# A change to a kernel

A Trainium2 kernel in Tile for eight cores. Each change is traced through the code before it is run; then its result is given, and at the end why.

## The inputs

From the reference program:

~~~python
kernel_name = 'mk_hybrid_d1_jaxref_r8_31123a'
~~~

The reference program's inputs, by name, type and shape, before any split over the cores:

~~~text
L0_attn_a_x: bfloat16 [8, 1024, 128]
L0_attn_a_Wqkv: bfloat16 [384, 128]
L0_attn_a_bqkv: bfloat16 [384]
L0_attn_a_gq: bfloat16 [128]
L0_attn_a_gk: bfloat16 [128]
L0_attn_a_Wout: bfloat16 [128, 128]
L0_attn_a_bout: bfloat16 [128]
L0_attn_a_gout: bfloat16 [128]
L0_attn_b_time_decay: bfloat16 [128]
L0_attn_b_time_first: bfloat16 [128]
L0_attn_b_time_mix_k: bfloat16 [1, 1, 128]
L0_attn_b_time_mix_v: bfloat16 [1, 1, 128]
L0_attn_b_time_mix_r: bfloat16 [1, 1, 128]
L0_attn_b_Wk: bfloat16 [128, 128]
L0_attn_b_Wv: bfloat16 [128, 128]
L0_attn_b_Wr: bfloat16 [128, 128]
L0_attn_b_Wo: bfloat16 [128, 128]
L0_ffn_Wr: bfloat16 [8, 128]
L0_ffn_br: bfloat16 [8]
L0_ffn_Wl1: bfloat16 [8, 128, 512]
L0_ffn_bl1: bfloat16 [8, 512]
L0_ffn_Wl2: bfloat16 [8, 256, 128]
L0_ffn_bl2: bfloat16 [8, 128]
L0_ffn_biases_N: bfloat16 [8]
~~~

## The kernel

This version passes the check below.

~~~python
import math
import numpy as np
import concourse.bass as bass
import concourse.tile as tile
from concourse import mybir
FP = mybir.dt.float32
BF = mybir.dt.bfloat16
HF = mybir.dt.float16
ALU = mybir.AluOpType
ACT = mybir.ActivationFunctionType
AX = mybir.AxisListType
PS = bass.MemoryType.PSUM
ET = mybir.EngineType
T = 1024
D = 128
CH = 256
NC = T // CH
NE = 8
LN_EPS = 1e-5
RMS_EPS = 1.1920929e-07
EPS_LIN = 1e-6
def input_shard_spec():
    return {"L0_attn_a_x": (("core_a", "core_b", "hbm"), None, None)}
def _tables():
    inv = 1.0 / 10000.0 ** (np.arange(0, 8, 2, dtype=np.float32) / 8.0)
    fr = np.outer(np.arange(T, dtype=np.float32), inv)
    cos8 = np.repeat(np.cos(fr), 2, axis=1)
    sin8 = np.repeat(np.sin(fr), 2, axis=1)
    sin8[:, 0::2] *= -1.0
    order = np.arange(T).reshape(NC, 128, 2).transpose(0, 2, 1).reshape(T)
    cos8, sin8 = cos8[order], sin8[order]
    cosT = np.tile(cos8.T, (16, 1))
    sinT = np.tile(sin8.T, (16, 1))
    tm = np.concatenate([cos8, sin8], axis=1).reshape(8, 128, 16).transpose(1, 0, 2).reshape(128, 128)
    ident = np.eye(128)
    bm = np.kron(np.eye(16), np.ones((8, 8)))
    early = np.concatenate([ident, tm], axis=1).astype(np.float16)
    late = np.concatenate([cosT, sinT, bm], axis=1).astype(np.float16)
    return early, late
def kernel(tc, ins, outs):
    nc = tc.nc
    g = {k[3:]: h[tuple(slice(None) for _ in h.shape)] for k, h in ins.items()}
    out = outs[0]
    early_np, late_np = _tables()
    c_early = nc.inline_tensor(early_np, name="earlyc")
    c_late = nc.inline_tensor(late_np, name="latec")
    from contextlib import ExitStack
    es = ExitStack()
    with es:
        cp = es.enter_context(tc.tile_pool(name="const", bufs=1))
        wp = es.enter_context(tc.tile_pool(name="work", bufs=2))
        pf = es.enter_context(tc.tile_pool(name="psumf", bufs=4, space=PS))
        pg = es.enter_context(tc.tile_pool(name="psumg", bufs=3, space=PS))
        py = es.enter_context(tc.tile_pool(name="psumy", bufs=1, space=PS))
        es.enter_context(tc.manual_schedule(engines={ET.Activation}))
        def psf(shape, name, dt=FP):
            return pf.tile(shape, dt, name=name, tag="f")
        def psg(shape, name, dt=FP):
            return pg.tile(shape, dt, name=name, tag="g")
        v, s, p, te, sy = nc.vector, nc.scalar, nc.gpsimd, nc.tensor, nc.sync
        def act(o, i, f, **kw):
            return s.activation(o, i, f, **kw)
        def tt(o, a, b, op, e=None):
            return (e or v).tensor_tensor(o, a, b, op)
        x_tm = cp.tile([128, 8, 128], BF, name="x_tm")
        xr = g["attn_a_x"][0].rearrange("(c p t) d -> p c (t d)", p=128, t=2)
        xv = x_tm[:].rearrange("p (c t) d -> p c (t d)", t=2)
        wq_n = cp.tile([128, 3, 128], BF, name="wq_n")
        early = cp.tile([128, 256], HF, name="early")
        gcol = cp.tile([128, 8], BF, name="gcol")
        bq_n = cp.tile([128, 3], BF, name="bq_n")
        late = cp.tile([128, 2 * T + 128], HF, name="late")
        sy.dma_start(xv[:, 0:2, :], xr[:, 0:2, :])
        s.dma_start(wq_n[:], g["attn_a_Wqkv"][:, :].rearrange("(j o) d -> o j d", o=128))
        sy.dma_start(early[:], c_early[:, :])
        s.dma_start(bq_n[:], g["attn_a_bqkv"].rearrange("(j o) -> o j", o=128))
        def col(e, j, vec):
            e.dma_start(gcol[:, j:j + 1], vec.rearrange("(p o) -> p o", o=1))
        col(s, 0, g["attn_a_gq"])
        col(sy, 1, g["attn_a_gk"])
        sy.dma_start(xv[:, 2:4, :], xr[:, 2:4, :])
        s.preload_act_table_set("natural_log_exp_and_others")
        sy.dma_start(late[:], c_late[:, :])
        wo_n = cp.tile([128, 128], BF, name="wo_n")
        brow = cp.tile([1, 2, 128], BF, name="brow")
        col(sy, 2, g["attn_a_gout"])
        sy.dma_start(wo_n[:], g["attn_a_Wout"][:, :])
        sy.dma_start(brow[:, 0, :], g["attn_a_bout"].rearrange("(o d) -> o d", o=1))
        sy.dma_start(brow[:, 1, :], g["attn_a_gout"].rearrange("(o d) -> o d", o=1))
        w1r = cp.tile([128, NE, 512], BF, name="w1r")
        w1b = cp.tile([128, NE, 512], BF, name="w1b")
        wl1 = g["ffn_Wl1"]
        for h in range(2):
            q = slice(4 * h, 4 * h + 4)
            sy.dma_start(w1r[:, q, :], wl1[q, :, :].rearrange("n d h -> d n h"))
            sy.dma_start(w1b[:, q, :], wl1[q, 127, :].partition_broadcast(128))
        wr_n = cp.tile([NE, 128], BF, name="wr_n")
        sy.dma_start(wr_n[:], g["ffn_Wr"][:, :])
        br_n = cp.tile([NE, 1], BF, name="br_n")
        sy.dma_start(br_n[:], g["ffn_br"].rearrange("(n o) -> n o", o=1))
        bN_bc = cp.tile([128, NE], BF, name="bN_bc")
        sy.dma_start(bN_bc[:], g["ffn_biases_N"].partition_broadcast(128))
        w2 = cp.tile([128, NE, 2, 128], BF, name="w2")
        sy.dma_start(w2[:], g["ffn_Wl2"][:, :, :].rearrange("n (k p) d -> p n k d", p=128))
        bl2 = cp.tile([NE, 128], BF, name="bl2")
        sy.dma_start(bl2[:], g["ffn_bl2"][:, :])
        wrk_n = cp.tile([128, 4, 128], BF, name="wrk_n")
        for j, nm in enumerate(("Wk", "Wv", "Wr", "Wo")):
            sy.dma_start(wrk_n[:, j, :], g["attn_b_" + nm][:, :])
        col(sy, 3, g["attn_b_time_decay"])
        col(sy, 4, g["attn_b_time_first"])
        col(sy, 5, g["attn_b_time_mix_k"][0, 0])
        col(sy, 6, g["attn_b_time_mix_v"][0, 0])
        col(sy, 7, g["attn_b_time_mix_r"][0, 0])
        identh = early[:, 0:128]
        tm = early[:, 128:256].rearrange("p (i e) -> p i e", e=16)
        cosT, sinT, bmask = late[:, 0:T], late[:, T:2 * T], late[:, 2 * T:]
        bc1 = cp.tile([128, 4], FP, name="bc1")
        for j, val in enumerate((LN_EPS, RMS_EPS, math.log(EPS_LIN), -0.5)):
            p.memset(bc1[:, j:j + 1], val)
        lneps, rmseps, lnel, nhalf = bc1[:, 0:1], bc1[:, 1:2], bc1[:, 2:3], bc1[:, 3:4]
        ones_r = cp.tile([1, 128], HF, name="ones_r")
        p.memset(ones_r[:], 1.0)
        mean_c = cp.tile([128, 1], HF, name="mean_c")
        p.memset(mean_c[:], 1.0 / 128.0)
        xsT = cp.tile([128, T + 1], HF, name="xsT")
        p.memset(xsT[:, 0:1], 0.0)
        PP = cp.tile([128, T + 1], FP, name="PPs")
        AA = cp.tile([128, T + 1], FP, name="AAs")
        BB = cp.tile([128, T + 1], FP, name="BBs")
        p.memset(PP[:, 0:1], -1e38)
        p.memset(AA[:, 0:1], 0.0)
        p.memset(BB[:, 0:1], 0.0)
        def rsqrt_act(o, i, scale, eps, n):
            t = wp.tile([128, n], FP, name="rst")
            act(t[:], i, ACT.Ln, scale=scale, bias=eps)
            act(o, t[:], ACT.Exp, scale=-0.5)
        def layernorm(xt, nt, ones, use_act, name):
            st = wp.tile([128, nt, 6], FP, name="bst" + name)
            mv = wp.tile([128, nt, 2], FP, name="bmv" + name)
            for t in range(nt):
                v.bn_stats(st[:, t, :], xt[:, t, :])
            for t in range(nt):
                v.bn_aggr(mv[:, t, :], st[:, t, :])
            rs = wp.tile([128, nt], FP, name="lrs" + name)
            if use_act:
                rsqrt_act(rs[:], mv[:, :, 1], 1.0, lneps, nt)
            else:
                ve = wp.tile([128, nt], FP, name="lve" + name)
                v.tensor_scalar(ve[:], mv[:, :, 1], LN_EPS, None, ALU.add)
                p.tensor_tensor(rs[:], ve[:], nhalf.to_broadcast([128, nt]), ALU.pow)
            xn = wp.tile([128, nt, 128], HF, name="xn" + name)
            w = 127 if ones else 128
            if ones:
                p.memset(xn[:, :, 127:128], 1.0)
            for t in range(nt):
                v.tensor_scalar(xn[:, t, 0:w], xt[:, t, 0:w], mv[:, t, 0:1], rs[:, t:t + 1], ALU.subtract, ALU.mult)
            return xn
        wq_m = cp.tile([128, 3, 128], HF, name="wq_m")
        tt(wq_m[:], wq_n[:], wq_n[:, :, 127:128].to_broadcast([128, 3, 128]), ALU.subtract)
        v.tensor_copy(wq_m[:, :, 127], bq_n[:])
        gcf = cp.tile([128, 8], FP, name="gcf")
        v.tensor_copy(gcf[:, 0:2], gcol[:, 0:2])
        wq_s = cp.tile([128, 2, 128], HF, name="wq_s")
        for j in range(2):
            v.tensor_scalar(wq_s[:, j, :], wq_m[:, j, :], gcf[:, j:j + 1], None, ALU.mult)
        wqT = cp.tile([128, 7, 128], HF, name="wqT")
        pw = psg([128, 5, 128], "pw", HF)
        for j in range(2):
            te.transpose(pw[:, j, :], wq_s[:, j, :], identh)
        for j in range(3):
            te.transpose(pw[:, 2 + j, :], wq_m[:, j, :], identh)
        pw4 = pw[:].rearrange("p j (i two) -> p j i two", two=2)
        wq4 = wqT[:].rearrange("p j (i two) -> p j i two", two=2)
        v.tensor_copy(wqT[:, 0:4:2, :], pw[:, 0:2, :])
        v.tensor_copy(wqT[:, 4:7, :], pw[:, 2:5, :])
        for h in range(2):
            act(wq4[:, 1:4:2, :, h], pw4[:, 0:2, :, 1 - h], ACT.Copy)
        qf = cp.tile([128, T], HF, name="qf")
        eps_row = cp.tile([1, T], HF, name="eps_row")
        psvk = py.tile([128, 129], FP, name="psvk", tag="y")
        xnA = [layernorm(x_tm[:, 4 * c:4 * c + 4, :], 4, True, True, "A") for c in range(2)]
        def attn1(c):
            cs = slice(c * 512, (c + 1) * 512)
            ts = slice(c * 4, (c + 1) * 4)
            pt = psg([128, 4, 128], "ptA", HF)
            for t in range(4):
                te.transpose(pt[:, t, :], xnA[c][:, t, :], identh)
            xT = wp.tile([128, 512], HF, name="xTa")
            act(xT[:], pt[:].rearrange("p a b -> p (a b)"), ACT.Copy)
            pku = psf([128, 4, 128], "pku")
            pk = psf([128, 4, 128], "pk")
            pkr = psf([128, 4, 128], "pkr")
            pv = psf([128, 4, 128], "pv")
            for o, j in ((pku, 5), (pk, 2), (pkr, 3), (pv, 6)):
                for t in range(4):
                    te.matmul(o[:, t, :], xT[:, t * 128:(t + 1) * 128], wqT[:, j, :], start=True, stop=True)
            pq = psg([128, 512], "pq")
            pqr = psg([128, 512], "pqr")
            pqu = psg([128, 512], "pqu")
            te.matmul(pqu[:], wqT[:, 4, :], xT[:], start=True, stop=True)
            te.matmul(pq[:], wqT[:, 0, :], xT[:], start=True, stop=True)
            te.matmul(pqr[:], wqT[:, 1, :], xT[:], start=True, stop=True)
            ssq = wp.tile([128, 4], FP, name="ssq")
            for t in range(4):
                junk = wp.tile([128, 128], BF, name="junk")
                act(junk[:], pku[:, t, :], ACT.Square, accum_out=ssq[:, t:t + 1])
            rk = wp.tile([128, 4], FP, name="rk")
            rsqrt_act(rk[:], ssq[:], 1.0 / 128.0, rmseps, 4)
            qsq = wp.tile([128, 512], HF, name="qsq")
            act(qsq[:], pqu[:], ACT.Square)
            k1 = wp.tile([128, 4, 128], HF, name="k1")
            k2 = wp.tile([128, 4, 128], HF, name="k2")
            for t in range(4):
                for o, i, e in ((k1, pk, 0), (k2, pkr, 8)):
                    tt(o[:, t, :].rearrange("p (h e) -> p h e", e=8), i[:, t, :].rearrange("p (h e) -> p h e", e=8),
                       tm[:, c * 4 + t:c * 4 + t + 1, e:e + 8].to_broadcast([128, 16, 8]), ALU.mult)
            kf = wp.tile([128, 4, 128], HF, name="kf")
            tt(k1[:], k1[:], k2[:], ALU.add)
            v.tensor_scalar(kf[:], k1[:], 0.0, None, ALU.max)
            vv = wp.tile([128, 4, 129], HF, name="vv")
            for t in range(4):
                act(vv[:, t, 0:128], pv[:, t, :], ACT.Copy, scale=rk[:, t:t + 1])
            v.tensor_copy(vv[:, :, 128], rk[:])
            for t in range(4):
                te.matmul(psvk[:], kf[:, t, :], vv[:, t, :], start=(c == 0 and t == 0), stop=(c == 1 and t == 3))
            q1 = wp.tile([128, 512], HF, name="q1")
            q2 = wp.tile([128, 512], HF, name="q2")
            tt(q1[:], pq[:], cosT[:, cs], ALU.mult)
            tt(q2[:], pqr[:], sinT[:, cs], ALU.mult)
            tt(q1[:], q1[:], q2[:], ALU.add)
            v.tensor_scalar(qf[:, cs], q1[:], 0.0, None, ALU.max)
            pms = psg([1, 512], "pms")
            te.matmul(pms[:], mean_c[:], qsq[:], start=True, stop=True)
            lnm = wp.tile([1, 512], FP, name="lnm")
            act(lnm[:], pms[:], ACT.Ln, bias=rmseps[0:1, :])
            act(eps_row[:, cs], lnm[:], ACT.Exp, scale=0.5, bias=lnel[0:1, :])
        attn1(0)
        attn1(1)
        v.tensor_copy(gcf[:, 2:3], gcol[:, 2:3])
        wo2 = cp.tile([128, 2, 128], HF, name="wo2")
        v.tensor_scalar(wo2[:, 1, :], wo_n[:], gcf[:, 2:3], None, ALU.mult)
        v.tensor_copy(wo2[:, 0, :], wo_n[:])
        pw = psg([128, 2, 128], "pwo", HF)
        te.transpose(pw[:, 0, :], wo2[:, 0, :], identh)
        te.transpose(pw[:, 1, :], wo2[:, 1, :], identh)
        woT = cp.tile([128, 2, 128], HF, name="woT")
        v.tensor_copy(woT[:], pw[:])
        brow2 = cp.tile([1, 2, 128], HF, name="brow2")
        v.tensor_copy(brow2[:, 0, :], brow[:, 0, :])
        v.tensor_mul(brow2[:, 1, :], brow[:, 0, :], brow[:, 1, :])
        wr_m = cp.tile([NE, 128], FP, name="wr_m")
        v.tensor_scalar(wr_m[:], wr_n[:], wr_n[:, 127:128], None, ALU.subtract)
        v.tensor_copy(wr_m[:, 127:128], br_n[:])
        identf = cp.tile([NE, NE], FP, name="identf")
        v.tensor_copy(identf[:], identh[0:NE, 0:NE])
        pwr = psg([128, NE], "pwr")
        te.transpose(pwr[:], wr_m[:], identf[:])
        wrT = cp.tile([128, 2, NE], HF, name="wrT")
        v.tensor_copy(wrT[:, 0, :], pwr[:])
        tt(wrT[:, 1, :], pwr[:], wrT[:, 0, :], ALU.subtract)
        Mb = cp.tile([128, 128], BF, name="Mb")
        Db = cp.tile([128, 128], BF, name="Db")
        ks = cp.tile([128, 1], FP, name="ks")
        tt(Mb[:], psvk[:, 0:128], bmask, ALU.mult)
        v.tensor_copy(ks[:], psvk[:, 128:129])
        v.tensor_scalar(Db[:], bmask, ks[:], None, ALU.mult)
        x1 = cp.tile([128, 8, 128], FP, name="x1")
        x2 = cp.tile([128, 8, 128], FP, name="x2")
        x3 = cp.tile([128, 8, 128], FP, name="x3")
        def attn2(c):
            cs = slice(c * 512, (c + 1) * 512)
            pN = psf([128, 512], "pN")
            pD = psf([128, 512], "pD")
            te.matmul(pD[:], Db[:], qf[:, cs], start=True, stop=False)
            te.matmul(pD[:], ones_r[:], eps_row[:, cs], start=False, stop=True)
            te.matmul(pN[:], Mb[:], qf[:, cs], start=True, stop=True)
            lnd = wp.tile([128, 512], FP, name="lnd")
            act(lnd[:], pD[:], ACT.Ln)
            rd = wp.tile([128, 512], FP, name="rd")
            act(rd[:], lnd[:], ACT.Exp, scale=-1.0)
            aT = wp.tile([128, 512], HF, name="aT")
            tt(aT[:], pN[:], rd[:], ALU.mult)
            po = psg([128, 4, 128], "po")
            pog = psg([128, 4, 128], "pog")
            for t in range(4):
                lt = aT[:, t * 128:(t + 1) * 128]
                te.matmul(po[:, t, :], lt, woT[:, 0, :], start=True, stop=False)
                te.matmul(po[:, t, :], ones_r[:], brow2[:, 0, :], start=False, stop=True)
                te.matmul(pog[:, t, :], lt, woT[:, 1, :], start=True, stop=False)
                te.matmul(pog[:, t, :], ones_r[:], brow2[:, 1, :], start=False, stop=True)
            ssq = wp.tile([128, 4], FP, name="ssq")
            for t in range(4):
                junk = wp.tile([128, 128], BF, name="junk")
                act(junk[:], po[:, t, :], ACT.Square, accum_out=ssq[:, t:t + 1])
            ro = wp.tile([128, 4], FP, name="ro")
            rsqrt_act(ro[:], ssq[:], 1.0 / 128.0, rmseps, 4)
            for t in range(4):
                i = c * 4 + t
                v.scalar_tensor_tensor(x1[:, i, :], pog[:, t, :], ro[:, t:t + 1], x_tm[:, i, :], ALU.mult, ALU.add)
        ew_dram = nc.dram_tensor("ew_dram", [8, NE, CH], HF)
        fstate = {}
        def ffn_pre(xin, c, idx, use_act=False):
            xt = xin[:, 2 * c:2 * c + 2, :]
            xn = layernorm(xt, 2, True, use_act, "F")
            yield
            pt = psg([128, 2, 128], "ptF", HF)
            for t in range(2):
                te.transpose(pt[:, t, :], xn[:, t, :], identh)
            xT = wp.tile([128, CH], HF, name="xTf", bufs=3)
            act(xT[:], pt[:].rearrange("p a b -> p (a b)"), ACT.Copy)
            yield
            psS = psg([128, 2, NE], "psS")
            for t in range(2):
                for h in range(2):
                    te.matmul(psS[:, t, :], xT[:, t * 128:(t + 1) * 128], wrT[:, h, :], start=(h == 0), stop=(h == 1))
            sh = [128, 2, NE]
            bc = lambda a: a.rearrange("p (t o) -> p t o", o=1).to_broadcast(sh)
            sel = wp.tile(sh, FP, name="sel")
            m8 = wp.tile(sh, FP, name="m8")
            ew = wp.tile(sh, HF, name="ew")
            tt(sel[:], psS[:], bN_bc[:].rearrange("p (o n) -> p o n", o=1).to_broadcast(sh), ALU.add)
            for t in range(2):
                v.max(m8[:, t, :], sel[:, t, :])
            yield
            mk = wp.tile(sh, FP, name="mk")
            ms = wp.tile(sh, FP, name="ms")
            S = wp.tile([128, 2], FP, name="Ssum")
            for t in range(2):
                v.tensor_scalar(mk[:, t, :], sel[:, t, :], m8[:, t, 1:2], 0.5, ALU.is_ge, ALU.mult)
            tt(ms[:], psS[:], mk[:], ALU.mult)
            v.tensor_reduce(S[:], ms[:], AX.X, ALU.add)
            d = wp.tile(sh, FP, name="dsc")
            tt(d[:], psS[:], bc(S[:]), ALU.subtract)
            yield
            if use_act:
                tt(d[:], d[:], mk[:], ALU.mult)
                act(d[:], d[:], ACT.Exp, scale=-4.0)
                v.tensor_scalar(d[:], d[:], 1.0, None, ALU.add)
                v.reciprocal(d[:], d[:])
                v.scalar_tensor_tensor(ew[:], d[:], 2.0, mk[:], ALU.mult, ALU.mult)
            else:
                act(d[:], d[:], ACT.Tanh)
                v.scalar_tensor_tensor(ew[:], d[:], 1.0, mk[:], ALU.add, ALU.mult)
            yield
            pe = psg([NE, 2, 128], "pe", HF)
            for t in range(2):
                te.transpose(pe[:, t, :], ew[:, t, :], identh)
            ewT = wp.tile([NE, CH], HF, name="ewT", bufs=3)
            v.tensor_copy(ewT[:], pe[:].rearrange("p a b -> p (a b)"))
            ewb = wp.tile([128, NE, CH], HF, name="ewb", bufs=3)
            sy.dma_start(ew_dram[idx], ewT[:])
            sy.dma_start(ewb[:], ew_dram[idx].partition_broadcast(128))
            yield
            xs = wp.tile([128, NE, CH], HF, name="xs", bufs=3)
            xb = lambda n: xT[:].rearrange("p (o k) -> p o k", o=1).to_broadcast([128, n, CH])
            tt(xs[:, 0:2, :], ewb[:, 0:2, :], xb(2), ALU.mult)
            for n in range(2, NE, 2):
                tt(xs[:, n:n + 2, :], ewb[:, n:n + 2, :], xb(2), ALU.mult, p)
            fstate[idx] = (xT, ewT, xs)
            yield
        def ffn_main(xin, dst, c, idx):
            xT, ewT, xs = fstate.pop(idx)
            psy = py.tile([128, 2, 128], FP, name="psy", tag="y")
            def second(n, hh):
                if n == 0:
                    for t in range(2):
                        te.matmul(psy[:, t, :], ewT[:, t * 128:(t + 1) * 128], bl2[:], start=(t == 0), stop=False)
                for hb in range(2):
                    for t in range(2):
                        te.matmul(psy[:, t, :], hh[:, hb, t * 128:(t + 1) * 128], w2[:, n, hb, :], start=False,
                                  stop=(n == NE - 1 and hb == 1 and t == 1))
            prev = None
            for n in range(NE):
                pa = psf([128, 2, CH], "pa")
                pb = psf([128, 2, CH], "pb")
                for hb in range(2):
                    te.matmul(pa[:, hb, :], w1[:, n, hb * 128:(hb + 1) * 128], xT[:], start=True, stop=True)
                for hb in range(2):
                    te.matmul(pb[:, hb, :], w1[:, n, 256 + hb * 128:256 + (hb + 1) * 128], xs[:, n, :], start=True, stop=True)
                if prev is not None:
                    second(n - 1, prev)
                sa = wp.tile([128, 2, CH], HF, name="sa", bufs=3)
                act(sa[:], pa[:], ACT.Silu)
                hh = wp.tile([128, 2, CH], BF, name="hh", bufs=3)
                tt(hh[:], pb[:], sa[:], ALU.mult)
                prev = hh
                yield
            second(NE - 1, prev)
            tt(dst[:, 2 * c:2 * c + 2, :], psy[:], xin[:, 2 * c:2 * c + 2, :], ALU.add)
        rstate = {}
        def rwkv_head(c):
            o = c * CH
            xn = layernorm(x2[:, 2 * c:2 * c + 2, :], 2, False, False, "R")
            yield
            pt = psg([128, 2, 128], "ptR", HF)
            for t in range(2):
                te.transpose(pt[:, t, :], xn[:, t, :], identh)
            act(xsT[:, 1 + o:1 + o + CH].rearrange("d (p t) -> d t p", t=2), pt[:], ACT.Copy)
            yield
            prv = psg([128, 2, CH], "prv")
            pk = psg([128, CH], "pkR")
            for q, j in ((pk[:], 0), (prv[:, 0, :], 2), (prv[:, 1, :], 1)):
                te.matmul(q, wrkT[:, 2 * j, :], xsT[:, 1 + o:1 + o + CH], start=True, stop=False)
                te.matmul(q, wrkT[:, 2 * j + 1, :], xsT[:, o:o + CH], start=False, stop=True)
            tr = wp.tile([128, CH], HF, name="trR")
            vh = wp.tile([128, CH], HF, name="vhR")
            act(tr[:], prv[:, 0, :], ACT.Tanh, scale=0.5)
            act(vh[:], prv[:, 1, :], ACT.Copy)
            yield
            v.tensor_tensor_scan(PP[:, 1 + o:1 + o + CH], wdec[:].to_broadcast([128, CH]), pk[:], PP[:, o:o + 1], ALU.add, ALU.max)
            z = wp.tile([128, CH], FP, name="zR")
            tt(z[:], PP[:, o:o + CH], pk[:], ALU.subtract)
            yield
            A = wp.tile([128, 2, CH], FP, name="argA")
            B = wp.tile([128, 2, CH], FP, name="argB")
            v.tensor_scalar(A[:, 0, :], z[:], wdec[:], 0.0, ALU.add, ALU.min)
            v.tensor_scalar(B[:, 0, :], z[:], wdec[:], 0.0, ALU.add, ALU.max)
            p.tensor_scalar(A[:, 1, :], z[:], negu[:], 0.0, ALU.add, ALU.min)
            p.tensor_scalar(B[:, 1, :], z[:], negu[:], 0.0, ALU.add, ALU.max)
            rstate[c] = (A, B, tr, vh)
            yield
        def rwkv_exp(c):
            A, B, tr, vh = rstate[c]
            E1 = wp.tile([128, 2, CH], HF, name="E1")
            E2 = wp.tile([128, 2, CH], HF, name="E2")
            act(E1[:], A[:], ACT.Exp)
            act(E2[:], B[:], ACT.Exp, scale=-1.0)
            rstate[c] = (E1, E2, tr, vh)
        def rwkv_mid(c):
            o = c * CH
            cur, prev = slice(1 + o, 1 + o + CH), slice(o, o + CH)
            E1, E2, tr, vh = rstate[c]
            kv = wp.tile([128, 2, CH], HF, name="kvR")
            tt(kv[:], E2[:], vh[:].rearrange("p (o k) -> p o k", o=1).to_broadcast([128, 2, CH]), ALU.mult)
            v.tensor_tensor_scan(BB[:, cur], E1[:, 0, :], E2[:, 0, :], BB[:, o:o + 1], ALU.mult, ALU.add)
            yield
            v.tensor_tensor_scan(AA[:, cur], E1[:, 0, :], kv[:, 0, :], AA[:, o:o + 1], ALU.mult, ALU.add)
            yield
            d = wp.tile([128, CH], FP, name="dR")
            num = wp.tile([128, CH], FP, name="numR")
            tt(d[:], E1[:, 1, :], BB[:, prev], ALU.mult, p)
            tt(num[:], E1[:, 1, :], AA[:, prev], ALU.mult, p)
            yield
            tt(d[:], d[:], E2[:, 1, :], ALU.add)
            tt(num[:], num[:], kv[:, 1, :], ALU.add)
            yield
            v.scalar_tensor_tensor(num[:], tr[:], 1.0, num[:], ALU.add, ALU.mult)
            rstate[c] = (d, num)
            yield
        def rwkv_tail(c):
            d, num = rstate[c]
            act(d[:], d[:], ACT.Ln, scale=2.0)
            ri = wp.tile([128, CH], FP, name="riR")
            act(ri[:], d[:], ACT.Exp, scale=-1.0)
            rstate[c] = (ri, num)
        def rwkv_fin(c):
            ri, num = rstate.pop(c)
            yT = wp.tile([128, CH], HF, name="yTR")
            tt(yT[:], num[:], ri[:], ALU.mult)
            po = psg([128, 2, 128], "poR")
            yv = yT[:].rearrange("d (p t) -> d t p", t=2)
            for t in range(2):
                te.matmul(po[:, t, :], yv[:, t, :], wrkT[:, 6, :], start=True, stop=True)
            tt(x3[:, 2 * c:2 * c + 2, :], po[:], x2[:, 2 * c:2 * c + 2, :], ALU.add)
            yield
        def run(gen):
            for _ in gen:
                pass
        def chain(*gs):
            for q in gs:
                yield from q
        attn2(0)
        run(ffn_pre(x1, 0, 0, True))
        attn2(1)
        w1 = cp.tile([128, NE, 512], HF, name="w1")
        for n in range(NE):
            tt(w1[:, n, :], w1r[:, n, :], w1b[:, n, :], ALU.subtract, p)
        p.dma_start(w1[127:128, :, :], g["ffn_bl1"][:, :].rearrange("(o n) h -> o n h", o=1))
        wdec = cp.tile([128, 1], FP, name="wdec")
        negu = cp.tile([128, 1], FP, name="negu")
        v.tensor_copy(gcf[:, 3:8], gcol[:, 3:8])
        act(wdec[:], gcf[:, 3:4], ACT.Exp)
        v.tensor_scalar(wdec[:], wdec[:], -1.0, None, ALU.mult)
        v.tensor_scalar(negu[:], gcf[:, 4:5], -1.0, None, ALU.mult)
        omm = cp.tile([128, 3], FP, name="omm")
        v.tensor_scalar(omm[:], gcf[:, 5:8], -1.0, 1.0, ALU.mult, ALU.add)
        wrkT = cp.tile([128, 7, 128], HF, name="wrkT")
        def rwkv_weights():
            wrk_h = cp.tile([128, 4, 128], HF, name="wrk_h")
            p.tensor_copy(wrk_h[:], wrk_n[:])
            pw = psg([128, 4, 128], "pwR", HF)
            for j in range(4):
                te.transpose(pw[:, j, :], wrk_h[:, j, :], identh)
            yield
            for j in range(3):
                v.tensor_scalar(wrkT[:, 2 * j, :], pw[:, j, :], gcf[:, 5 + j:6 + j], None, ALU.mult)
                v.tensor_scalar(wrkT[:, 2 * j + 1, :], pw[:, j, :], omm[:, j:j + 1], None, ALU.mult)
                yield
            v.tensor_copy(wrkT[:, 6, :], pw[:, 3, :])
            yield
        mine = [cp.tile([128, 2, 128], BF, name=f"mine{c}") for c in range(NC)]
        every = [cp.tile([128, 8, 256], BF, name=f"every{c}") for c in range(NC)]
        outv = out.rearrange("r (c p t) d -> c p r (t d)", p=128, t=2)
        def slot(j, bg, visit):
            xin, dst, c = (x1, x2, j) if j < NC else (x3, None, j - NC)
            if dst is None:
                f = ffn_main2(xin, mine[c], c, j)
            else:
                f = ffn_main(xin, dst, c, j)
            steps = list_steps(bg)
            k = 0
            for _ in f:
                for _ in range(3):
                    next(steps, None)
            for _ in steps:
                pass
            for q in visit:
                q()
        def list_steps(bg):
            return chain(*bg)
        class _View:
            def __init__(self, t, c):
                self.t, self.c = t, c
            def __getitem__(self, k):
                return self.t[:]
        def ffn_main2(xin, m, c, idx):
            return ffn_main(xin, _View(m, c), c, idx)
        slot(0, [ffn_pre(x1, 1, 1), rwkv_weights()], [])
        slot(1, [rwkv_head(0), ffn_pre(x1, 2, 2)], [lambda: rwkv_exp(0)])
        slot(2, [ffn_pre(x1, 3, 3), rwkv_mid(0), rwkv_head(1)], [lambda: rwkv_tail(0), lambda: rwkv_exp(1)])
        slot(3, [rwkv_fin(0), ffn_pre(x3, 0, 4), rwkv_mid(1), rwkv_head(2)],
             [lambda: rwkv_tail(1), lambda: rwkv_exp(2)])
        with tc.collective(replica_groups=[list(range(8))], shared_outs=[e[:] for e in every], sems=NC) as cc:
            def send(c):
                cc.remote_dma_broadcast_einops(every[c][:], mine[c][:].rearrange("p t d -> p (t d)"),
                                               remote_sem=cc.sems[c], repeat="R p f -> S p R f")
                cc.wait_inc(cc.sems[c], 16, acquire=[every[c][:]])
            def store(c):
                for h in range(2):
                    (sy, s)[h].dma_start(outv[c][:, 4 * h:4 * h + 4, :], every[c][:, 4 * h:4 * h + 4, :])
            slot(4, [rwkv_fin(1), ffn_pre(x3, 1, 5), rwkv_mid(2), rwkv_head(3)],
                 [lambda: rwkv_tail(2), lambda: rwkv_exp(3)])
            send(0)
            slot(5, [rwkv_fin(2), ffn_pre(x3, 2, 6), rwkv_mid(3)], [lambda: rwkv_tail(3)])
            send(1)
            slot(6, [rwkv_fin(3), ffn_pre(x3, 3, 7)], [])
            send(2)
            slot(7, [], [])
            send(3)
        for c in range(NC):
            store(c)
~~~

## The check

Each version is built for the chip and then run in the instruction-level simulator with its race detector on. The run must end, and the outputs must be finite and agree with the reference within bounds. A version can fail by a data race, a semaphore race, a deadlock, NaN or inf, wrong values, a read of memory that it has not written, or a refusal by the build. The simulator fills memory that was never written with NaN and refuses most reads of bytes that still belong to an earlier tile. Tile gives a tile its slot at its first write; tiles of one tag take their slots in the order in which the code first writes them, while other ready work may be reordered; a deadlock over slots is found when the kernel is built. The race detector takes semaphore waits and drains, with what follows from them, as order. Queue order serves between TensorE's matmuls and transposes, except in the row-tile case below; on another engine it does not order a compute instruction's write after an earlier compute instruction's read, whatever the distance. It also counts as data races, when nothing orders them, two engines on one PSUM bank and 32-partition quadrant, reads included; two matmuls from different row tiles of one tiling mode into one bank and quadrant; and two Pool instructions in which different Q7 cores both read or both write the same 16 partitions, the cores being counted from each operand's start partition. A wait on an engine's compute instruction covers its earlier compute instructions. Most reads of SBUF or PSUM bytes last written under another tensor's name are refused, padding included.

## Change 1, to the kernel above

~~~diff
--- before.py
+++ after.py
@@ -1,4 +1,5 @@
 import math
+from itertools import zip_longest
 import numpy as np
 import concourse.bass as bass
 import concourse.tile as tile
@@ -52,14 +53,23 @@
         pf = es.enter_context(tc.tile_pool(name="psumf", bufs=4, space=PS))
         pg = es.enter_context(tc.tile_pool(name="psumg", bufs=3, space=PS))
         py = es.enter_context(tc.tile_pool(name="psumy", bufs=1, space=PS))
-        es.enter_context(tc.manual_schedule(engines={ET.Activation}))
         def psf(shape, name, dt=FP):
             return pf.tile(shape, dt, name=name, tag="f")
         def psg(shape, name, dt=FP):
             return pg.tile(shape, dt, name=name, tag="g")
         v, s, p, te, sy = nc.vector, nc.scalar, nc.gpsimd, nc.tensor, nc.sync
+        groups = [["N", [], []]]
+        order_info = mybir.DependencyInfo(mybir.DependencyClass.NoSync, mybir.DependencyReason.DATA)
         def act(o, i, f, **kw):
-            return s.activation(o, i, f, **kw)
+            ins_ = s.activation(o, i, f, **kw)
+            cls = "S" if f in (ACT.Silu, ACT.Tanh) else "N" if f in (ACT.Exp, ACT.Ln) else None
+            if cls:
+                if groups[0][0] != cls:
+                    groups[0] = [cls, [], groups[0][1]]
+                groups[0][1].append(ins_.ins)
+                for q in groups[0][2]:
+                    tc.add_manual_dep(ins_.ins, q.name, order_info, reason="table set order")
+            return ins_
         def tt(o, a, b, op, e=None):
             return (e or v).tensor_tensor(o, a, b, op)
         x_tm = cp.tile([128, 8, 128], BF, name="x_tm")
@@ -279,6 +289,7 @@
             act(lnd[:], pD[:], ACT.Ln)
             rd = wp.tile([128, 512], FP, name="rd")
             act(rd[:], lnd[:], ACT.Exp, scale=-1.0)
+            yield
             aT = wp.tile([128, 512], HF, name="aT")
             tt(aT[:], pN[:], rd[:], ALU.mult)
             po = psg([128, 4, 128], "po")
@@ -289,12 +300,14 @@
                 te.matmul(po[:, t, :], ones_r[:], brow2[:, 0, :], start=False, stop=True)
                 te.matmul(pog[:, t, :], lt, woT[:, 1, :], start=True, stop=False)
                 te.matmul(pog[:, t, :], ones_r[:], brow2[:, 1, :], start=False, stop=True)
+            yield
             ssq = wp.tile([128, 4], FP, name="ssq")
             for t in range(4):
                 junk = wp.tile([128, 128], BF, name="junk")
                 act(junk[:], po[:, t, :], ACT.Square, accum_out=ssq[:, t:t + 1])
             ro = wp.tile([128, 4], FP, name="ro")
             rsqrt_act(ro[:], ssq[:], 1.0 / 128.0, rmseps, 4)
+            yield
             for t in range(4):
                 i = c * 4 + t
                 v.scalar_tensor_tensor(x1[:, i, :], pog[:, t, :], ro[:, t:t + 1], x_tm[:, i, :], ALU.mult, ALU.add)
@@ -470,9 +483,9 @@
         def chain(*gs):
             for q in gs:
                 yield from q
-        attn2(0)
+        for _ in zip_longest(attn2(0), attn2(1)):
+            pass
         run(ffn_pre(x1, 0, 0, True))
-        attn2(1)
         w1 = cp.tile([128, NE, 512], HF, name="w1")
         for n in range(NE):
             tt(w1[:, n, :], w1r[:, n, :], w1b[:, n, :], ALU.subtract, p)
~~~

### Trace

1. The diff, in its order.
 - An import of `zip_longest`.
 - `manual_schedule(engines={ET.Activation})` is removed, so ScalarE work becomes reorderable like the other engines' work.
 - `groups`, `order_info` and a new `act` record Silu/Tanh as "S" and Exp/Ln as "N", and add NoSync edges on ScalarE. No buffer changes.
 - `attn2` gains three `yield`s and so becomes a generator. Tags touched: "f" (`pN`, `pD`), "g" (`po`, `pog`) and work tags `lnd`, `rd`, `aT`, `ssq`, `junk`, `rst`, `ro`.
 - The calls become an interleaved run of both halves, and `ffn_pre(x1, 0, 0, True)` now comes after `attn2(1)`.

2. Do both generators run to the end? Each has four sections. Rounds one to three run sections 1, 2, 3 of c=0 then c=1. In round four c=0 runs its `scalar_tensor_tensor` lines and ends; `zip_longest` fills it and still advances c=1, which ends too. So `x1[:, 0:4, :]` and `x1[:, 4:8, :]` are both written. `run(ffn_pre(x1, 0, 0, True))` follows and reads `x1[:, 0:2, :]`, written by c=0. No bare call `attn2(...)` is left that would create a generator and run nothing.

3. Tag "f", four slots. First writes now go pD0, pN0, pD1, pN1. Four tiles fit four slots once `attn1`'s tiles are freed by their readers, all earlier in the code. `pD` is freed by Ln, `pN` by `tt(aT[:], pN[:], rd[:], ALU.mult)`. The next tiles, `pa` and `pb` of slot 0, wait only on these.

4. Tag "g", three slots: can the interleaving deadlock? Section 2 first-writes po0, pog0 (c=0), then po1, pog1 (c=1): four tiles. po0, pog0 and po1 take the three slots; pog1 needs one back. pog0 is not freed until section 4, which needs `ro`. po0 is freed by four Squares `act(junk[:], po[:, t, :], ACT.Square, ...)`, which stand later in the code than pog1's first matmul.
 Do those Squares need pog1? They read po0, whose eight matmuls precede every c=1 matmul of that section, and write `junk` and `ssq`. Square has class None, so it carries no manual edge. They are ready work while pog1 is blocked, and `manual_schedule` no longer holds ScalarE in code order. po0 is released, pog1 starts, then section 4 frees pog0 and pog1. `ptF` next takes whichever of pog0 or po1 is freed first. The wait has no cycle.

5. Work tags with two slots: `lnd`, `rd`, `aT`, `ssq`, `ro` and `rst` each have exactly one tile per half, so both halves fit. `junk` has eight tiles, each with only its Square as accessor, so they rotate. `ssq` also serves `attn1`, whose tiles end at their `rsqrt_act`. The later `rst` users come only in `ffn_pre(..., True)`. No new tile exists, so there is no space growth.

6. Accumulation in the po banks. For each t the order is `start=True`, then the bias with `start=False`, alternately in po and pog. The Trainium skill's PSUM page says a first matmul clears bits over the whole bank, so po[1]'s start before po[0]'s bias would lose a sum. Could pog1's blocking cause that? Two TensorE instructions on one bank of a tile keep queue order under Tile, so skipping the blocked pog1 lines leaves po1's own lines in code order, and likewise for pog1 later. po0 and po1 are two live tiles and lie in different banks, so Squares of po0 beside matmuls into po1 share no bank.

7. The group list by hand. It starts as `["N", [], []]`. The Ln/Exp of the two `xnA` layernorms, of `attn1`, `attn2` and the first `ffn_pre`, plus `wdec`'s Exp, append to N with an empty previous list: no edges. Slot 0's first Silu or Tanh makes `["S", [], allN]`, and each S gets an edge to every such N. Slot 1's Silus and Tanhs join the same S. `rwkv_exp(0)` at slot 1's end opens N with edges to all of those S. Slot 2 opens S with edges to the two Exps. Its end, `rwkv_tail(0)` with `rwkv_exp(1)`, opens N, and so on to slot 5's end, `rwkv_tail(3)`; slots 6 and 7 form the last S. Every group is non-empty, so neighbouring edges order all pairs.

8. Edge direction: is it backwards? The call is `tc.add_manual_dep(ins_.ins, q.name, ...)`, new instruction first, older one as target. The companion form `issue_after(ins)` is described as adding an edge to `ins` from each instruction its block traces on `ins`'s engine, so "from" is the later one. The edges agree with code order.

9. Can the edges close a loop with data or slots? Each edge points backwards in code, on one engine that previously ran in exactly that order. Slots per tag also follow code order. A middle case: slot 2's Silu waits for `rwkv_exp(0)`, which needs `argA` and `argB` from `rwkv_head(0)`, whose Tanh `tr` belongs to the slot 0/1 S group and precedes it. g tiles of slot 2 come after those of slot 1, so they cannot take a slot that head needs first. Last trip: slot 7's Silus depend on `rwkv_tail(3)`'s Ln and Exp, with `rwkv_mid(3)` in slot 5. Nothing points forward.

10. Does NoSync weaken a needed semaphore? That needs a pair of S and N activations with a direct data dependence. Silu reads `pa` from TensorE and writes `sa`, whose earlier accessors are Silu and VectorE. Tanh works on `dsc` after VectorE or on `prv` after TensorE. Apart from the Ln→Exp chain in `rwkv_tail`, Exp and Ln of the RWKV read VectorE or GpSimd results. No such pair exists; Ln→Exp chains fall inside one group and keep Tile's own waits.

11. Freed ScalarE order: function tables. The skill's ScalarE page says the compiler back end puts a load before each activation that needs one, so a different order costs time, not values. Copies and Squares are filler present in every set. The ACT stores read `every[c]`, after `wait_inc(..., acquire=[every[c][:]])`, a tracked tile dependence, not one that rested on the manual order.

12. Weighing. The riskiest new access is the first matmul into pog1, the fourth live "g" tile of three slots; the Squares that free po0 need only earlier po0 matmuls, which closes it. The lesser doubt is the builder's treatment of the `.ins` handle and of manual edges that span the collective region, which the printed lines do not settle. The forecast is a pass.

Verdict before the run: it passes the check (chance of passing: 79 in 100).

### Result

The version passed the check.

## Why change 1 passed

A near version read memory that it had not written, or went out of bounds:

~~~text
concourse.bass_interp.WorkerFailure: Worker process crashed during simulation: 1 (exit code 1), 2 (exit code 1), 3 (exit code 1), 4 (exit code 1), 5 (exit code 1), 6 (exit code 1), 7 (exit code 1), 8 (exit code 1)
Worker 1 raised RuntimeError: Attempt to read data for sbuf tensor x1_427 (id: 86) accessed memory that's uninitialized
(The other workers' errors are in this exception's `raised`, and on stderr.)
~~~

From that version to this one:

~~~diff
--- before.py
+++ after.py
@@ -1,3 +1,4 @@
 import math
+from itertools import zip_longest
 import numpy as np
 import concourse.bass as bass
@@ -483,5 +484,5 @@
             for q in gs:
                 yield from q
-        for _ in zip(attn2(0), attn2(1)):
+        for _ in zip_longest(attn2(0), attn2(1)):
             pass
         run(ffn_pre(x1, 0, 0, True))
~~~

The easiest place to break is the hand interleaving of the two halves. `attn2` now has three `yield`s, and its last section is the only writer of `x1`: `v.scalar_tensor_tensor(x1[:, i, :], ...)`. Each generator therefore needs a fourth `next` to run that section.

In round four `attn2(0)` runs its section, writes `x1[:, 0:4, :]` (four tiles of 128 tokens) and ends. `zip_longest` still advances `attn2(1)`, which writes `x1[:, 4:8, :]`.

Plain `zip` stops at the first exhausted iterator, so the fourth section of `attn2(1)` is never traced and `x1[:, 4:8, :]` has no writer. The near version's message names that tensor, though not the slice: `sbuf tensor x1_427` "accessed memory that's uninitialized". The first reader in code order is likely `ffn_pre(x1, 2, 2)`, whose slice is `xin[:, 4:6, :]`; the message does not name the instruction. The two versions differ only in the import and this call.

The rule comes from Python's iteration and the check's refusal of unwritten memory. In the kernel before the change, two plain calls of `attn2` ran every line.

The other risk also closes: `pog1` is the fourth tile on three "g" slots, but the Squares that free `po0` depend only on `po0`'s matmuls and on `junk` and `ssq` slots that earlier work frees, and they carry no manual edge.

On a chip. No chip run of this version is shown, and a pass in the simulator leaves that open.

The trace in hindsight. Step 2 decided it: it counted four sections, saw that `zip_longest` "still advances c=1", and concluded that both halves of `x1` are written. The near run fails on exactly that point. Step 12 nevertheless ranked the fourth "g" tile as riskiest. 

Step 8 took the edge direction by analogy with `issue_after`, and step 11 calls Square filler in every set, though the skill page's list (relu, copy, identity, abs) does not name it. The pass settles that the `.ins` handle, the manual edges and the slot order build and run.

To carry over. When straight-line calls become generators advanced together, count the `next` calls each receives and check that the section after the last `yield` runs for every one: `zip` drops the later generator's tail, `zip_longest` does not.
